# A change to a kernel

A Trainium2 kernel in raw Bass. Each change is traced through the code before it is run; then its result is given, and at the end why.

## The inputs

The reference program's inputs, by name, type and shape:

~~~text
x: float32 [12500, 96]
src: int32 [412500]
dst: int32 [412500]
edge_attr_4: float32 [412500, 4]
edge_weight1: float32 [412500, 1]
L0_gnn_W_l0: float32 [1, 96]
L0_gnn_b_l0: float32 [96]
L0_gnn_W_l1: float32 [96, 96]
L0_gnn_b_l1: float32 [96]
L0_gnn_W00: float32 [96, 96]
L0_gnn_b00: float32 [96]
L0_gnn_W01: float32 [96, 96]
L0_gnn_b01: float32 [96]
L0_gnn_W10: float32 [96, 96]
L0_gnn_b10: float32 [96]
L0_gnn_W11: float32 [96, 96]
L0_gnn_b11: float32 [96]
L1_gnn_W_node: float32 [96, 96]
L1_gnn_b_node: float32 [96]
L1_gnn_g_node: float32 [96]
L1_gnn_beta_node: float32 [96]
L1_gnn_W_edge: float32 [4, 96]
L1_gnn_b_edge: float32 [96]
L1_gnn_g_edge: float32 [96]
L1_gnn_beta_edge: float32 [96]
L1_gnn_W_msg: float32 [288, 96]
L1_gnn_b_msg: float32 [96]
L1_gnn_g_msg: float32 [96]
L1_gnn_beta_msg: float32 [96]
~~~

## The kernel

This version passes the check below. Parts that the changes do not touch are left out, as marked.

~~~python
from contextlib import ExitStack
import concourse.bass as bass
from concourse import mybir
F32 = mybir.dt.float32
BF16 = mybir.dt.bfloat16
I32 = mybir.dt.int32
ALU = mybir.AluOpType
ACT = mybir.ActivationFunctionType
AX_X = mybir.AxisListType.X
P = 128
T = 26
W = 112
R = 32
CH = 4
CHUNKS = [(t, min(CH, T - t)) for t in range(0, T, CH)]
NC_ = len(CHUNKS)
V = 4
U = 2
# ... lines 19 to 24 stand in the diff
UN = 10
EPS = 1e-5
def slabs_of(edges):
    return -(-edges // (T * P * V)) * V
def inner_steps(n, npad, slabs):
    halves, step = slabs // U, NODE_TILES * P
    steps = min((n * (halves - 1) // halves - P) // step, npad // step, halves - 1)
    return max(steps // (V // U) * (V // U), 0)
GROUPS = [(0, (NC_ + 1) // 2 - 1), *((c, c) for c in range((NC_ + 1) // 2, NC_))]
def group_tiles(g):
    first, last = GROUPS[g]
    return CHUNKS[first][0], sum(CHUNKS[last])
def need(eng, sem, count):
    if not isinstance(count, int) or count > 0:
        eng.wait_ge(sem, count)
def opening(k):
    return isinstance(k, int) and k == 0
# ... lines 42 to 46 left out
def phases(eng, iters, start, body):
    body(0, 0)
    for lo, hi, late in ((1, start, 0), (start, min(start + 1, iters), 1), (start + 1, iters, 2)):
# ... lines 50 to 55 stand in the diff
    def of(self, ins):
        ins.then_inc(self.sem, 1)
    def wait(self, eng, name, i):
        eng.wait_ge(self.sem, len(self.names) * i + self.names.index(name) + 1)
def staged(eng, iters, width, plan, ahead=None, start=None, side=()):
    parts = V // U
    half = width // parts
    def beside(k, late, q):
        h, at = q // half, q % half
        for place, stage in side:
            if late > 0 and place == at:
                stage((k - start) * parts + h)
            if (late > 1 or (late and h)) and place == at + half:
                stage((k - start) * parts + h - 1)
    def body(k, late):
        if ahead:
            ahead(k)
        for q in range(width):
            beside(k, late, q)
            for lag, stage in plan:
                if q >= lag:
                    stage(k, q - lag)
# ... lines 78 to 87 stand in the diff
def chunk(q):
    t0, nt = CHUNKS[q % NC_]
    return q // NC_, q % NC_, t0, nt
def gnn_kernel(nc, a, out):
    NPAD, C = a["x_rows"].shape
    N = a["nodes"]
    E = a["edges"]
    S = slabs_of(E)
    ITERS = S // V
    STEP = NODE_TILES * P
    STEPS = NPAD // STEP
    TILES = NPAD // P
# ... lines 100 to 102 left out
    KW = a["w_hid0"].shape[0]
    KE = a["w_hid1"].shape[0]
    HEADS = S * NC_
# ... lines 106 to 111 left out
    with ctx:
        def sb(name, shape, dt=F32, where=ctx):
            return where.enter_context(nc.sbuf_tensor(name, shape, dt))
        stage = [0]
        def pools(where, **banks):
            stage[0] += 1
            return {n: [where.enter_context(nc.psum_tensor(f"ps{stage[0]}_{n}{i}", [P, 512], F32)) for i in range(k)]
                    for n, k in banks.items()}
        class Sems(dict):
            def __init__(self, where, block):
                self.block = block
                where.callback(self.clear)
# ... lines 124 to 131 left out
        head_i = sb("head_i", [1, HEADS], I32)
# ... lines 133 to 135 left out
        ident = sb("ident", [P, P])
        node_row = sb("node_row", [P, P])
        first = sb("first", [P, TILES])
        ones = sb("ones", [P, P])
# ... lines 140 to 143 left out
        w_hid1 = sb("w_hid1", [KE + 1, C + R], BF16)
# ... lines 145 to 191 left out
            def go(ins):
                count[0] += 1
                ins.then_inc(sem, 1)
                return count[0]
# ... lines 196 to 310 left out
        def edge_pass(name, table, y=None, split_edges=False, stats=False, last=False):
            K = KE + 1 if last else KW
            HC = C + R if last else C
            M = C1 if last else C
            with ExitStack() as st:
                idx = early_idx
                got = early_got + [sb(f"{name}_got{j}", [P, T * C], F32, st) for j in range(EARLY, V)]
                AT = 64 if stats else 0
                row = [sb(f"{name}_row{r}", [AT + K, T * P], BF16, st) for r in range(U)]
                hid = [sb(f"{name}_hid{i}", [P, CH * P], F32, st) for i in range(2)]
# ... lines 321 to 327 stand in the diff
                    w_q = [sb(f"{name}_w_q{r}", [P, NC_ * C], F32, st) for r in range(U)]
                    sq = [sb(f"{name}_sq{i}", [P, CH * C], F32, st) for i in range(2)]
                    spread = sb("spread", [C, P], F32, st)
                    slab_sq = sb("slab_sq", [C, S], F32, st)
                    tot = sb("tot", [P, 2 * C], F32, st)
                    mom = sb("mom", [P, 2 * C], F32, st)
                    var = sb("var", [P, C], F32, st)
                    nf_in = sb("nf_in", [P, NODE_TILES * C], F32, st)
                    q_idx = sb(f"{name}_q_idx", [P, T], I32, st)
# ... lines 337 to 343 stand in the diff
                    xt = sb("xt", [C1, STEP], F32, st)
# ... lines 345 to 348 left out
                    nf = sb("nf", [P, NODE_TILES * C], F32, st)
# ... lines 350 to 366 left out
                if split_edges:
# ... lines 368 to 375 left out
                    hid_p = [sb(f"hid_p{i}", [KE, C], BF16, st) for i in range(3)]
                    hid_t = sb("hid_t", [KE, C], F32, st)
# ... lines 378 to 392 stand in the diff
                    s.update(early)
                block = st.enter_context(nc.Block())
                def left(k, q):
                    return Q * k + q - 1
                def turn(k, j):
                    return PAIRS * k + j // U
                def load_rows(sp, r, slab):
                    src, n = (ea_parts, 3 * D + 1) if last else (w_parts, 4)
                    at = bass.ds(slab * (T * P), T * P)
                    for i in range(3):
                        sp.dma_start(row[r][AT + i * n:AT + (i + 1) * n, :], src[:, at]).then_inc(s[f"row{r}"], 16)
                    if last:
                        sp.dma_start(row[r][KE:KE + 1, :], near[bass.ds(slab, 1), :]).then_inc(s[f"row{r}"], 16)
                    if stats:
                        for i in range(3):
                            n = 3 * D + 1
                            sp.dma_start(srow[r][i * n:(i + 1) * n, :], ea_parts[:, at]).then_inc(s[f"srow{r}"], 16)
                ROWS = 16 * (4 if last else 3)
# ... lines 411 to 451 stand in the diff
                    v.wait_ge(s["part0"], n + 1)
                    m3 = tiles_of(ps["pre"][b], nt, C)
                    v.scalar_tensor_tensor(out=m3, in0=m3, scalar=0.0, in1=part_of(q, 0, nt)[:, :, 0:C],
                                           op0=ALU.max, op1=ALU.subtract).then_inc(s["rem"], 1)
                def second_part(act, q, b, n):
                    nt = CHUNKS[q % NC_][1]
                    act.wait_ge(s["rem"], n + 1)
                    act.copy(part_of(q, 1, nt)[:, :, 0:C], tiles_of(ps["pre"][b], nt, C)).then_inc(s["part1"], 1)
                def third_part(v, q, b, n):
                    nt = CHUNKS[q % NC_][1]
# ... lines 462 to 474 stand in the diff
                    nt = CHUNKS[q % NC_][1]
# ... lines 476 to 488 stand in the diff
                        v.nop(nofuse=True)
                        v.bn_aggr(mv1[:], parts[:]).then_inc(s["flush"], 1)
                        v.wait_ge(s["flush"], slab + 1)
# ... lines 492 to 498 stand in the diff
                    nt = CHUNKS[q % NC_][1]
                    v.wait_ge(s["sq"], n + 1)
                    need(v, s["sumsq"], n)
# ... lines 502 to 508 stand in the diff
                        v.memset(x[:, 0:CH * C1], 1.0)
                        v.memset(x[:, CH * C1:3 * CH * C1], 0.0)
# ... lines 511 to 527 left out
                    if split_edges:
# ... lines 529 to 536 left out
                        for x, m, to in ((hid_f[0], pick[0], w_hid0[:]), (hid_f[1], pick[1], w_hid1[0:KE, 0:C])):
                            K = x.shape[0]
# ... lines 539 to 544 left out
                            go(v.scalar_tensor_tensor(out=to, in0=hid_p[2][0:K, :], scalar=m[:, 2:3], in1=hid_t[0:K, :],
                                                      op0=ALU.mult, op1=ALU.add))
                            done()
# ... lines 548 to 554 stand in the diff
                    v.sem_inc(s["step"], 1)
# ... lines 556 to 576 left out
                def norm_nodes(v):
                    go, done = chain(v, s["norm"])
                    for i in range(2):
                        go(v.tensor_tensor(tot[:, i * C:(i + 1) * C], acc[i][:, 0:C], acc[i][:, C:2 * C], ALU.add))
# ... lines 581 to 587 stand in the diff
                    go(v.tensor_tensor(var[:], mom[:, C:2 * C], var[:], ALU.subtract))
# ... lines 589 to 597 left out
                    go(v.tensor_tensor(node_b[:], gb_node[:, C:2 * C], var[:], ALU.subtract))
# ... lines 599 to 605 stand in the diff
                                              "nf0", "nf1", "acc0", "acc1")))
# ... lines 607 to 613 left out
                def load_features(sp, i):
                    sp.wait_ge(s["step"], i + 1)
# ... lines 616 to 618 left out
                def first_layer(i):
                    nc.tensor.wait_ge(s["step"], i + 1)
                    on_pe.of(nc.tensor.matmul(ps["node"][0][0:C, 0:STEP], w_conv[l][0][0:C, :], sums[0:C, node_cols(i)],
                                              start=True, stop=True))
                def second_cols(i):
                    on_act.wait(nc.tensor, "z", i)
                    on_pe.of(nc.tensor.matmul(ps["node"][0][0:C, 0:STEP], w_conv[l][1][0:C, :], z[0:C, :], start=True, stop=True))
# ... lines 626 to 628 left out
                        mm = nc.tensor.transpose(ps["node"][0][:, t * C:(t + 1) * C], cols[:, t * P:(t + 1) * P], ident[0:C, 0:C])
# ... lines 630 to 633 left out
                        mm = nc.tensor.matmul(ps["node"][0][:, t * C:(t + 1) * C], z[:, t * P:(t + 1) * P], w_conv[l][1][:],
                                              start=True, stop=True)
# ... lines 636 to 639 left out
                        mm = nc.tensor.transpose(ps["node"][0][0:C, t * P:(t + 1) * P], xs[:, t * C:(t + 1) * C], ident[:])
# ... lines 641 to 644 left out
                        mm = nc.tensor.matmul(ps["node"][0][:, t * 2 * C:(t + 1) * 2 * C], xt[:, t * P:(t + 1) * P],
                                              w_wide[:, 0:2 * C], start=True, stop=True)
                    on_pe.of(mm)
                def node_products(i):
                    on_act.wait(nc.tensor, "pq", i)
                    for t in range(NODE_TILES):
                        mm = nc.tensor.matmul(ps["node"][0][:, t * C:(t + 1) * C], xt[:, t * P:(t + 1) * P],
                                              w_wide[:, 2 * C:3 * C], start=True, stop=True)
# ... lines 653 to 693 left out
                    on_dve.of(nc.vector.tensor_copy(rows_out[:], ps["node"][0][:, 0:NODE_TILES * C]))
# ... lines 695 to 698 left out
                    on_dve.of(v.scalar_tensor_tensor(out=node_y(i), in0=ps["node"][0][:, 0:NODE_TILES * C], scalar=0.0,
                                                     in1=node_y(i), op0=ALU.max, op1=ALU.add))
# ... lines 701 to 724 left out
                        on_dve.of(v.tensor_scalar(nf[:, t * C:(t + 1) * C], ps["node"][0][:, t * C:(t + 1) * C],
                                                  0.0, is_node[:, bass.ds(i * NODE_TILES + t, 1)], ALU.max, ALU.mult))
# ... lines 727 to 732 left out
                def end_step(i):
                    v = nc.vector
                    on_dve.wait(v, "rows" if split_edges else "acc1", i)
                    v.sem_inc(s["step"], 1)
                def add_features(i):
# ... lines 738 to 741 left out
                    on_dve.wait(v, "scaled", i)
                    on_dve.of(v.tensor_tensor(node_y(i), node_y(i), nf_in[:], ALU.add))
                    on_dve.wait(v, "added", i)
                    v.sem_inc(s["step"], 1)
                def node_stages(eng):
# ... lines 747 to 758 stand in the diff
                    at = end_at(w) // P * C
# ... lines 760 to 847 left out
                            v.tensor_copy(rows_end[w][:, 0:WIDE], ps["pre"][w][:, 0:WIDE]).then_inc(s["e_rows"], 1)
# ... lines 849 to 854 left out
                        v.scalar_tensor_tensor(out=end_y(w), in0=ps["pre"][w][:, 0:WIDE], scalar=0.0, in1=end_y(w),
                                               op0=ALU.max, op1=ALU.add).then_inc(s["e_res"], 1)
# ... lines 857 to 927 left out
                def node_steps(eng, lo, summed):
# ... lines 929 to 937 left out
                    if eng is nc.tensor and not last:
                        for sem, count in summed:
                            eng.wait_ge(sem, count)
                        eng.nop(nofuse=True)
                    if stages and lo < STEPS:
                        with eng.Fori(lo, STEPS) as i:
# ... lines 944 to 952 stand in the diff
                            for g in range(len(GROUPS)):
                                t0, t1 = group_tiles(g)
                                sp.wait_ge(s[f"got{j}{g}"], 16 * (t1 - t0) * k)
                                sp.nop(nofuse=True)
                        load_idx(sp, j, k * V + j)
                    def next_idx(k, j, final):
# ... lines 959 to 961 left out
                        elif not final:
# ... lines 963 to 976 stand in the diff
                            load_piece(sp, k)
                            if opening(k):
# ... lines 979 to 1010 left out
                def split_piece(v, k):
# ... lines 1012 to 1015 left out
                    for i in range(3):
                        part = e_p[:, i * n:(i + 1) * n]
                        ins = v.tensor_copy(part, rest)
# ... lines 1019 to 1023 left out
                def gpsimd_windows(gp):
                    def body(k):
                        for j in range(V):
                            for g, (_, end) in enumerate(GROUPS):
                                if not opening(k):
                                    gp.wait_ge(s["add"], Q * (k - 1) + NC_ * j + end + 1)
# ... lines 1030 to 1033 left out
                                    continue
                                for t in range(*group_tiles(g)):
# ... lines 1036 to 1051 stand in the diff
                        need(pe, s["part2"], left(k, q))
                        if last:
                            pe.wait_ge(s["hot_t"], Q * k + q + 1)
                            if c == 0:
                                pe.wait_ge(s[f"qc{j % U}"], turn(k, j) + 1)
# ... lines 1057 to 1063 stand in the diff
                        if c == 0:
                            need(pe, s[f"win{r}"], turn(k, j))
# ... lines 1066 to 1108 stand in the diff
                        j, c, _, _ = chunk(q)
                        if c < NC_ - 1:
# ... lines 1111 to 1117 stand in the diff
                            v.tensor_reduce(slab_sum[:, bass.ds(k * V + j, 1)], turned[r][0:C, :], AX_X, ALU.add).then_inc(s["ssum"], 1)
# ... lines 1119 to 1127 stand in the diff
                        j, c, _, _ = chunk(q)
                        for g, (start, _) in enumerate(GROUPS):
# ... lines 1130 to 1135 stand in the diff
                        if c == 0:
                            r = j % U
                            v.wait_ge(s[f"q{r}"], 16 * NC_ * (turn(k, j) + 1))
# ... lines 1139 to 1154 stand in the diff
                def sync_general(sp):
                    if split_edges:
# ... lines 1157 to 1194 left out
                def tensor_general(pe):
                    def body(k):
                        pe.wait_ge(s["row0"], ROWS * (k + 1))
                        if stats:
# ... lines 1199 to 1207 stand in the diff
                                mm = pe.matmul(ps["pre"][0][:, t * C:(t + 1) * C], hid[0][0:C if last else C1, t * P:(t + 1) * P],
                                               (w_e1 if last else w_e0)[:], start=True, stop=True)
                            mm.then_inc(s["pre"], 1)
                            pe.wait_ge(s["part2"], n + 1)
                            pe.nop(nofuse=True)
# ... lines 1213 to 1219 stand in the diff
                def scalar_general(act):
                    if split_edges:
                        repeat(act, ITERS, lambda k: copy_piece(act, k))
# ... lines 1223 to 1232 stand in the diff
                    repeat(act, S, body)
                def vector_general(v):
                    if split_edges:
                        repeat(v, ITERS, lambda k: split_piece(v, k))
                    def body(k):
# ... lines 1238 to 1243 left out
                        for c, (t0, nt) in enumerate(CHUNKS):
                            n = k * NC_ + c
                            if last:
# ... lines 1247 to 1253 stand in the diff
                                if c == 0:
                                    v.wait_ge(s["qgot"], 16 * T * (k + 1))
                                at = got[0][:, t0 * C:(t0 + nt) * C]
                                v.tensor_tensor(at, at, got[1][:, t0 * C:(t0 + nt) * C], ALU.add).then_inc(s["qadd"], 1)
                                v.wait_ge(s["qadd"], 2 * n + 1)
# ... lines 1259 to 1264 stand in the diff
                            with v.Fori(0, NW) as w:
# ... lines 1266 to 1273 stand in the diff
                                at = sums[0:M, bass.ds(w * P, P)]
                                v.tensor_tensor(at, at, ps["win"][0][0:M, 0:P], ALU.add).then_inc(s["win0"], 1)
# ... lines 1276 to 1278 left out
                        v.drain().then_inc(s["slab"], 1)
                    repeat(v, S, body)
                    if last:
                        v.tensor_reduce(slab_sum[:, 0:1], sums[0:C, :], AX_X, ALU.add).then_inc(s["ssum"], 1)
                        v.wait_ge(s["ssum"], 1)
# ... lines 1284 to 1292 stand in the diff
                            eng.wait_ge(s["step"], STEPS + 1)
                            eng.wait_ge(s["n_out"], (16 if split_edges else 48) * STEPS + 1)
# ... lines 1295 to 1298 left out
                def _(sp):
# ... lines 1300 to 1315 left out
                def _(gp):
                    both(gp, gpsimd_windows, gpsimd_general)
                @block.tensor
                def _(pe):
                    if last:
                        pe.wait_ge(s["f_in"], 2)
# ... lines 1322 to 1328 stand in the diff
                    pe.nop(nofuse=True)
                    both(pe, tensor_windows, tensor_general)
                @block.scalar
                def _(act):
                    if split_edges:
                        act.wait_ge(s["wf"], 16)
                        for bank, at in cuts:
                            act.copy(bank, w_f[:, at]).then_inc(s["wx"], 1)
# ... lines 1337 to 1358 left out
                        v.tensor_copy(sumsq[:], squares).then_inc(s["summed"], 1)
# ... lines 1360 to 1375 left out
        def finish(y):
            BANK, BANKS, TURN = 5, 4, 10
# ... lines 1378 to 1440 left out
                            v.bn_stats(parts[:, t * 6:(t + 1) * 6], tile(t)).then_inc(s["st"], 1)
# ... lines 1442 to 1500 left out
def kernel(x, src, dst, edge_attr_4, edge_weight1, **w):
# ... lines 1502 to 1504 left out
    N, C = x.shape
    E = src.shape[0]
    S = slabs_of(E)
    EPAD = S * T * P
    NPAD = -(-N // (UN * NODE_TILES * P)) * UN * NODE_TILES * P
# ... lines 1510 to 1545 left out
        "node_row": np.tile(np.arange(P, dtype=f32), (P, 1)),
        "is_node": (np.arange(NPAD) < N).astype(f32).reshape(-1, P).T,
        "first": np.tile(np.arange(0, NPAD, P, dtype=f32), (P, 1)),
# ... lines 1549 to 1573 left out
~~~

## The check

Each version is built for the chip and then run in the instruction-level simulator with its race detector on. The run must end, and the outputs must be finite and agree with the reference within bounds. A version can fail by a data race, a semaphore race, a deadlock, NaN or inf, wrong values, a read of memory that it has not written, or a refusal by the build. The simulator fills memory that was never written with NaN and refuses most reads of bytes that still belong to an earlier tile.

## Change 1, to the kernel above

~~~diff
--- before.py
+++ after.py
@@ -19,6 +19,9 @@
 LEAD = 2
 EARLY = 2
 NB = 4
+AHEAD = 2
+SUMS = AHEAD + 3
+FOLDS = SUMS + 1
 Q = V * NC_
 QH = U * NC_
 NODE_TILES = 2
@@ -50,6 +53,18 @@
         if lo < hi:
             with eng.Fori(lo, hi) as k:
                 body(k, late)
+class Rounds:
+    def __init__(self, sem, rounds, step, first, places):
+        self.sem, self.rounds, self.step, self.first, self.places = sem, rounds, step, first, places
+        self.names, self.by_round = tuple(places), True
+    def of(self, ins):
+        if not self.by_round:
+            ins.then_inc(self.sem, 1)
+    def wait(self, eng, name, i):
+        if self.by_round:
+            eng.wait_ge(self.rounds, i * self.step + self.first + self.places[name] + 1)
+        else:
+            eng.wait_ge(self.sem, len(self.names) * i + self.names.index(name) + 1)
 class Marks:
     def __init__(self, sem, *names):
         self.sem, self.names = sem, names
@@ -78,10 +93,11 @@
                 elif not opening(k):
                     stage(k - 1, q - lag + width)
     phases(eng, iters, iters if start is None else start, body)
-    for place, stage in side:
-        if place >= half and start < iters:
-            stage((iters - start) * parts - 1)
-    for q in range(max(lag for lag, _ in plan)):
+    rounds = max(lag for lag, _ in plan)
+    for q in range(max([rounds, *(place - half + 1 for place, _ in side)])):
+        for place, stage in side:
+            if place == half + q and start < iters:
+                stage((iters - start) * parts - 1)
         for lag, stage in plan:
             if q < lag:
                 stage(iters - 1, width + q - lag)
@@ -321,7 +337,9 @@
                 msg = [sb(f"{name}_msg{i}", [P, CH * C], F32, st) for i in range(2)] if last else None
                 part = [sb(f"{name}_part{i}", [P, 3 * CH * C1], BF16, st) for i in range(NB)]
                 folded = sb(f"{name}_folded", [W, C1], F32, st)
-                hot = [sb(f"{name}_hot{i}", [P, CH * P], BF16, st) for i in range(2)]
+                hots = sb(f"{name}_hot", [P, NB * CH * W], BF16, st)
+                hot = [hots[:, i * CH * W:(i + 1) * CH * W] for i in range(NB)]
+                hot_wide = hots[:, 0:CH * P]
                 dst = sb(f"{name}_dst", [P, T], F32, st)
                 off = sb(f"{name}_off", [P, CH], F32, st)
                 if last:
@@ -337,7 +355,7 @@
                 WIDE, TW = 2 * NODE_TILES * C, 2 * NODE_TILES
                 if stats:
                     srow = [row[r][0:KE, :] for r in range(U)]
-                    feat = [sb(f"{name}_feat{i}", [C, CH * P], F32, st) for i in range(2)]
+                    feat = sb(f"{name}_feat", [C, CH * P], F32, st)
                     parts = sb(f"{name}_parts", [C, NC_ * 6], F32, st)
                     mv1 = sb(f"{name}_mv1", [C, 2], F32, st)
                     xs = sb("xs", [P, NODE_TILES * C], F32, st)
@@ -378,15 +396,16 @@
                     tail_f = sb("tail_f", [KE + 1, R], F32, st)
                     hid_loads = [(hid_f[0], a["w_hid0"]), (hid_f[1], a["w_hid1"]), (pick[0], a["pick0"]),
                                  (pick[1], a["pick1"]), (tail_f, a["tail"])]
-                ps = pools(st, hid=1, pre=2, win=2, own=1, **(dict(feat=1, node=1) if stats else dict(f=1, tot=1) if last else dict(node=1, e=1)))
+                ps = pools(st, hid=2, pre=2, win=2, **(dict(feat=1, node=1) if stats else dict(own=1, f=1) if last else dict(node=1, e=1)))
                 if split_edges:
                     pieces = -(-COLS // 512)
                     wide = -(-COLS // pieces)
                     cuts = [(x[:, 0:min(wide, COLS - c * wide)], slice(c * wide, min((c + 1) * wide, COLS)))
-                            for c, x in enumerate([*ps["hid"], *ps["pre"], *ps["win"], *ps["node"], *ps["own"]][:pieces])]
+                            for c, x in enumerate([*ps["hid"], *ps["pre"], *ps["win"], *ps["node"]][:pieces])]
                     assert len(cuts) == pieces and D * PIECE <= 512
-                iota = ps["own"][0][:, CH * C:CH * C + P]
-                squares = ps["own"][0][:, 0:CH * C]
+                iota = [x[:, CH * C:CH * C + P] for x in ((ps["own"] * 2) if last else ps["pre"])]
+                squares = ps["own"][0][:, 0:CH * C] if last else None
+                totals = ps["f"][0][:, C:3 * C] if last else None
                 turned = [x[:, 512 - W:512] for x in ps["win"]]
                 s = Sems(st, name)
                 if split_edges:
@@ -411,41 +430,37 @@
                 def load_idx(sp, j, slab):
                     load_slab_idx(sp, idx[j], slab, s[f"idx{j}"])
                 w_hid = w_hid1 if last else w_hid0_at if stats else w_hid0
-                def hidden(pe, r, q, n):
+                def hidden(pe, r, q, b, free):
                     t0, nt = CHUNKS[q % NC_]
-                    need(pe, s["rhid"], n)
+                    need(pe, s["rhid"], free)
                     if last:
-                        need(pe, s["hot_t"], n)
-                    pe.matmul(ps["hid"][0][0:HC, 0:nt * P], w_hid[:], row[r][AT:AT + K, t0 * P:(t0 + nt) * P],
-                              start=True, stop=True).then_inc(s["hid"], 1)
-                def features(pe, r, q, b, n, free):
+                        need(pe, s["hot_t"], free)
+                    return pe.matmul(ps["hid"][b][0:HC, 0:nt * P], w_hid[:], row[r][AT:AT + K, t0 * P:(t0 + nt) * P],
+                                     start=True, stop=True)
+                def features(pe, r, q, n):
                     t0, nt = CHUNKS[q % NC_]
                     need(pe, s["rf"], n)
-                    pe.matmul(ps["feat"][0][0:C, 0:nt * P], w_hid1[0:KE, 0:C], srow[r][:, t0 * P:(t0 + nt) * P],
-                              start=True, stop=True).then_inc(s["f"], 1)
-                def relu_hidden(act, q, b, n, free):
+                    return pe.matmul(ps["feat"][0][0:C, 0:nt * P], w_hid1[0:KE, 0:C], srow[r][:, t0 * P:(t0 + nt) * P],
+                                     start=True, stop=True)
+                def relu_hidden(act, q, b):
                     nt = CHUNKS[q % NC_][1]
-                    act.wait_ge(s["hid"], n + 1)
-                    need(act, s["pre"], free)
-                    act.activation(hid[b][0:C, 0:nt * P], ps["hid"][0][0:C, 0:nt * P], ACT.Relu).then_inc(s["rhid"], 1)
-                def relu_features(act, q, b, n, free):
+                    act.activation(hid[b][0:C, 0:nt * P], ps["hid"][b][0:C, 0:nt * P], ACT.Relu).then_inc(s["rhid"], 1)
+                def relu_features(act, q, n):
                     nt = CHUNKS[q % NC_][1]
-                    act.wait_ge(s["f"], n + 1)
-                    need(act, s["bn"], free)
-                    act.activation(feat[b][:, 0:nt * P], ps["feat"][0][0:C, 0:nt * P], ACT.Relu).then_inc(s["rf"], 1)
+                    need(act, s["bn"], n)
+                    act.activation(feat[:, 0:nt * P], ps["feat"][0][0:C, 0:nt * P], ACT.Relu).then_inc(s["rf"], 1)
                 def tiles_of(x, nt, stride):
                     return x[:, 0:nt * stride].rearrange("p (t c) -> p t c", c=stride)[:, :, 0:C]
                 def part_of(q, i, nt):
                     at = part[q % NB][:, i * CH * C1:i * CH * C1 + nt * C1]
                     return at.rearrange("p (t c) -> p t c", c=C1)
-                def relu_message(act, q, b, n, free, part_free):
+                def relu_message(act, q, b, n, free):
                     nt = CHUNKS[q % NC_][1]
                     m3 = tiles_of(ps["pre"][b], nt, C)
                     act.wait_ge(s["add"], n + 1)
                     if last:
                         need(act, s["sq"], free)
                         act.activation(tiles_of(msg[b], nt, C), m3, ACT.Relu).then_inc(s["msg"], 1)
-                    need(act, s["seg"], part_free)
                     act.activation(part_of(q, 0, nt)[:, :, 0:C], m3, ACT.Relu).then_inc(s["part0"], 1)
                 def subtract_first(v, q, b, n):
                     nt = CHUNKS[q % NC_][1]
@@ -462,13 +477,13 @@
                     v.wait_ge(s["part1"], n + 1)
                     v.tensor_tensor(part_of(q, 2, nt)[:, :, 0:C], tiles_of(ps["pre"][b], nt, C), part_of(q, 1, nt)[:, :, 0:C],
                                     ALU.subtract).then_inc(s["part2"], 1)
-                def sum_tile(pe, bank, hot_b, q, t, start, stop):
+                def sum_tile(pe, bank, q, t, start, stop):
                     parts = part[q % NB][:].rearrange("p (i x) -> p i x", i=3)[:, :, t * C1:t * C1 + M]
-                    return pe.matmul(bank[0:W, 0:3 * M].rearrange("p (i c) -> p i c", i=3), hot_b[:, t * W:(t + 1) * W], parts,
+                    return pe.matmul(bank[0:W, 0:3 * M].rearrange("p (i c) -> p i c", i=3), hot[q % NB][:, t * W:(t + 1) * W], parts,
                                      start=start, stop=stop)
-                def sum_columns(pe, bank, hot_b, q, t, start, stop):
+                def sum_columns(pe, bank, q, t, start, stop):
                     for i in range(3):
-                        mm = pe.matmul(bank[0:M, 0:P], part_of(q, i, CH)[:, t, 0:M], hot_b[:, t * P:(t + 1) * P],
+                        mm = pe.matmul(bank[0:M, 0:P], part_of(q, i, CH)[:, t, 0:M], hot_wide[:, t * P:(t + 1) * P],
                                        start=start and i == 0, stop=stop and i == 2)
                     return mm
                 def square_message(act, q, b, n, sq_free):
@@ -476,13 +491,13 @@
                     act.wait_ge(s["msg"], n + 1)
                     need(act, s["sumsq"], sq_free)
                     act.activation(tiles_of(sq[b], nt, C), tiles_of(msg[b], nt, C), ACT.Square).then_inc(s["sq"], 1)
-                def batch_statistics(v, slab, q, b, n):
+                def batch_statistics(v, slab, q, n):
                     nt = CHUNKS[q % NC_][1]
                     c = q % NC_
                     v.wait_ge(s["rf"], n + 1)
                     if c == 0:
                         need(v, s["flush"], slab)
-                    v.bn_stats(parts[:, c * 6:(c + 1) * 6], feat[b][:, 0:nt * P]).then_inc(s["bn"], 1)
+                    v.bn_stats(parts[:, c * 6:(c + 1) * 6], feat[:, 0:nt * P]).then_inc(s["bn"], 1)
                     if c == NC_ - 1:
                         v.wait_ge(s["bn"], n + 1)
                         need(v, s["keep"], slab)
@@ -492,7 +507,6 @@
                         v.tensor_copy(slab_mv[:, bass.ds(slab * 2, 2)], mv1[:]).then_inc(s["keep"], 1)
                 def add_gathered(v, j, q, b, n):
                     t0, nt = CHUNKS[q % NC_]
-                    v.wait_ge(s["pre"], n + 1)
                     at = ps["pre"][b][:, 0:nt * C]
                     v.tensor_tensor(at, at, got[j][:, t0 * C:(t0 + nt) * C], ALU.add).then_inc(s["add"], 1)
                 def add_squares(v, q, b, n):
@@ -502,7 +516,8 @@
                     v.tensor_tensor(squares[:, 0:nt * C], squares[:, 0:nt * C], sq[b][:, 0:nt * C], ALU.add).then_inc(s["sumsq"], 1)
                 def prepare(v):
                     if not split_edges:
-                        v.tensor_copy(iota, node_row[:])
+                        for x in iota[:1 if last else 2]:
+                            v.tensor_copy(x, node_row[:])
                     for i in range(2):
                         v.memset(hid[i][64:P, :], 1.0)
                     for x in part:
@@ -548,7 +563,8 @@
                         go(v.tensor_copy(w_hid1[:, C:C + R], tail_f[:]))
                         v.wait_ge(s["const"], 16 * len(consts))
                         v.wait_ge(s["wp2"], len(cuts))
-                        go(v.tensor_copy(iota, node_row[:]))
+                        for x in iota:
+                            go(v.tensor_copy(x, node_row[:]))
                         done()
                         v.wait_ge(s["cols"], 16)
                     v.drain().then_inc(s["init"], 1)
@@ -581,7 +597,7 @@
                     done()
                     v.drain().then_inc(s["t_in"], 1)
                     v.wait_ge(s["t_pe"], 1)
-                    go(v.tensor_scalar(mom[:], ps["tot"][0][:, 0:2 * C], 1.0 / N, None, ALU.mult))
+                    go(v.tensor_scalar(mom[:], totals, 1.0 / N, None, ALU.mult))
                     done()
                     go(v.tensor_tensor(var[:], mom[:, 0:C], mom[:, 0:C], ALU.mult))
                     done()
@@ -599,7 +615,8 @@
                     done()
                 START = max(1, ITERS - STEPS // PAIRS) if last else FIRST
                 l = 1 if stats else 0
-                on_pe = Marks(s["n_pe"], *(("a", "b", "turn") if split_edges else ("a", "b", "turn", "pq", "nf")))
+                on_pe = Rounds(s["n_pe"], s["round"], QH, START * Q,
+                               dict(a=7, b=9, turn=11) if split_edges else dict(a=7, b=9, turn=13, pq=15, nf=QH + 3))
                 on_act = Marks(s["n_act"], *(("z", "cols", "sums") if split_edges else ("z", "clear", "root", "y", "xt", "pq", "sq")))
                 on_dve = Marks(s["n_dve"], *(("rows",) if split_edges else ("scaled", "added") if last else
                                              ("y", "stat0", "stat1", "aggr0", "aggr1", "recip", "shift", "x0", "x1",
@@ -747,12 +764,12 @@
                     if last:
                         return [(3, add_features)] if eng is nc.vector else []
                     if split_edges:
-                        return {nc.tensor: [(4, first_layer), (6, second_cols), (8, turn_cols)],
-                                nc.scalar: [(5, relu_z), (7, relu_cols), (10, store_h1)],
-                                nc.vector: [(9, copy_rows), (13, end_step)]}[eng]
-                    return {nc.tensor: [(4, first_layer), (6, second_rows), (10, turn_x2), (12, message_products), (QH, node_products)],
-                            nc.scalar: [(5, relu_z), (5, clear_sums), (8, root_y), (11, copy_x2), (13, store_pq), (QH + 2, square_nf)],
-                            nc.vector: [(7, residual), (9, layer_norm), (QH + 1, relu_nf), (QH + 3, add_nf), (QH + 3, end_step)]}[eng]
+                        return {nc.tensor: [(7, first_layer), (9, second_cols), (11, turn_cols)],
+                                nc.scalar: [(8, relu_z), (10, relu_cols), (13, store_h1)],
+                                nc.vector: [(12, copy_rows), (16, end_step)]}[eng]
+                    return {nc.tensor: [(7, first_layer), (9, second_rows), (13, turn_x2), (15, message_products), (QH + 3, node_products)],
+                            nc.scalar: [(8, relu_z), (8, clear_sums), (11, root_y), (14, copy_x2), (16, store_pq), (QH + 5, square_nf)],
+                            nc.vector: [(10, residual), (12, layer_norm), (QH + 4, relu_nf), (QH + 6, add_nf), (QH + 6, end_step)]}[eng]
                 def end_at(w):
                     return NPAD - (END - 2 * w) * STEP
                 def end_y(w):
@@ -944,9 +961,9 @@
                             for _, stage in stages:
                                 stage(i)
                 def sync_windows(sp):
-                    def free(sem, k, j):
+                    def free(lag, k, j):
                         if not opening(k) or j >= U:
-                            sp.wait_ge(s[sem], Q * k + NC_ * (j - U + 1))
+                            sp.wait_ge(s["round"], Q * k + NC_ * (j - U + 1) + lag)
                             sp.nop(nofuse=True)
                     def slab_idx(k, j):
                         if not opening(k):
@@ -963,14 +980,14 @@
                             slab_idx(k + 1, j + LEAD - V)
                     def slab_rows(k, j):
                         r = j % U
-                        free("hid", k, j)
-                        if stats:
-                            free("f", k, j)
+                        free(0, k, j)
                         load_rows(sp, r, k * V + j)
                         if last:
-                            free("pre", k, j)
-                            for c in range(NC_):
-                                h = sp.value_load(head_i[0:1, bass.ds((k * V + j) * NC_ + c, 1)], min_val=0, max_val=N - R)
+                            free(AHEAD, k, j)
+                            _, near_heads = nc.values_load_multi_w_load_instructions(
+                                head_i[0:1, bass.ds((k * V + j) * NC_, NC_)], engines=(mybir.EngineType.SP,), min_val=0, max_val=N - R,
+                                skip_runtime_bounds_check_because="the preparation clamps head_i")
+                            for c, h in enumerate(near_heads):
                                 sp.dma_start(w_q[r][C:C + R, c * C:(c + 1) * C], q_rows[bass.ds(h, R), :]).then_inc(s[f"q{r}"], 16)
                     def body(k, late, final=False):
                         if split_edges:
@@ -1036,16 +1053,20 @@
                                     gather(gp, table, got[j], idx[j], t, s[f"got{j}{g}"])
                     repeat(gp, ITERS, body)
                 def tensor_windows(pe):
+                    def final(k):
+                        return isinstance(k, int) and k == ITERS - 1
                     def hidden_rows(k, q):
                         j, c, _, _ = chunk(q)
                         r = j % U
                         if c == 0:
                             pe.wait_ge(s[f"row{r}"], ROWS * (turn(k, j) + 1))
-                        hidden(pe, r, q, Q * k + q)
+                        mm = hidden(pe, r, q, q % 2, left(k, q))
                         if stats:
                             if c == 0:
                                 pe.wait_ge(s[f"srow{r}"], 48 * (turn(k, j) + 1))
-                            features(pe, r, q, q % 2, Q * k + q, left(k, q))
+                            mm = features(pe, r, q, Q * k + q)
+                        if opening(k) and q < AHEAD:
+                            mm.then_inc(s["round"], 1)
                     def pre(k, q):
                         j, c, t0, nt = chunk(q)
                         pe.wait_ge(s["rhid"], Q * k + q + 1)
@@ -1057,7 +1078,7 @@
                         for t in range(nt):
                             mm = pe.matmul(ps["pre"][q % 2][:, t * C:(t + 1) * C], hid[q % 2][0:P if last else C1, t * P:(t + 1) * P],
                                            w_q[j % U][:, c * C:(c + 1) * C] if last else w_e0[:], start=True, stop=True)
-                        mm.then_inc(s["pre"], 1)
+                        mm.then_inc(s["round"], 1)
                     def segment(k, q):
                         j, c, t0, nt = chunk(q)
                         r = j % U
@@ -1066,43 +1087,47 @@
                         pe.wait_ge(s["part2"], Q * k + q + 1)
                         pe.wait_ge(s["hot"], Q * k + q + 1)
                         for t in range(nt):
-                            mm = sum_tile(pe, ps["win"][r], hot[q % 2], q, t, t0 + t == 0, t0 + t == T - 1)
-                        mm.then_inc(s["seg"], 1)
+                            mm = sum_tile(pe, ps["win"][r], q, t, t0 + t == 0, t0 + t == T - 1)
+                        if final(k) and q >= Q - (SUMS - AHEAD):
+                            mm.then_inc(s["round"], 1)
                     def turn_window(k, q):
                         j, c, _, _ = chunk(q)
                         if c == NC_ - 1:
                             pe.wait_ge(s["wsum"], k * V + j + 1)
-                            pe.transpose(turned[j % U][0:M, :], folded[:, 0:M], ident[0:W, 0:W]).then_inc(s["turned"], 1)
+                            mm = pe.transpose(turned[j % U][0:M, :], folded[:, 0:M], ident[0:W, 0:W])
+                            if final(k) and q == Q - 1:
+                                mm.then_inc(s["round"], 1)
                     def summed(i):
                         for r in range(U):
                             pe.wait_ge(s[f"win{r}"], i + START * PAIRS)
-                    staged(pe, ITERS, Q, [(0, hidden_rows), (1, pre), (4, turn_window), (3, segment)],
-                           start=START, side=([] if last else [(4, summed)]) + node_stages(pe))
+                    staged(pe, ITERS, Q, [(SUMS, segment), (0, hidden_rows), (FOLDS, turn_window), (AHEAD, pre)],
+                           start=START, side=([] if last else [(7, summed)]) + node_stages(pe))
                 def scalar_windows(act):
-                    plan = [(0, lambda k, q: relu_hidden(act, q, q % 2, Q * k + q, left(k, q)))]
-                    if stats:
-                        plan += [(0, lambda k, q: relu_features(act, q, q % 2, Q * k + q, left(k, q)))]
+                    def hidden_cols(k, q):
+                        act.wait_ge(s["round"], Q * k + q + 1)
+                        relu_hidden(act, q, q % 2)
+                        if stats:
+                            relu_features(act, q, Q * k + q)
                     def message(k, q):
-                        part_free = Q * k + q - NB + 1
-                        relu_message(act, q, q % 2, Q * k + q, left(k, q), part_free)
-                    plan += [(2, lambda k, q: second_part(act, q, q % 2, Q * k + q)), (1, message)]
+                        relu_message(act, q, q % 2, Q * k + q, left(k, q))
+                    plan = [(0, hidden_cols), (AHEAD, message), (AHEAD, lambda k, q: second_part(act, q, q % 2, Q * k + q))]
                     if last:
-                        plan += [(1, lambda k, q: square_message(act, q, q % 2, Q * k + q, left(k, q)))]
+                        plan += [(AHEAD, lambda k, q: square_message(act, q, q % 2, Q * k + q, left(k, q)))]
                     staged(act, ITERS, Q, plan, ahead=(lambda k: copy_piece(act, k)) if split_edges else None,
                            start=START, side=node_stages(act))
                 def vector_windows(v):
+                    def rounds(k, q):
+                        return Q * k + q + 1
                     def near_rows(k, q):
                         nt = chunk(q)[3]
-                        v.wait_ge(s["hid"], Q * k + q + 1)
-                        need(v, s["pre"], left(k, q))
-                        v.tensor_scalar(hid[q % 2][C:C + R, 0:nt * P], ps["hid"][0][C:C + R, 0:nt * P],
+                        v.wait_ge(s["round"], rounds(k, q))
+                        v.tensor_scalar(hid[q % 2][C:C + R, 0:nt * P], ps["hid"][q % 2][C:C + R, 0:nt * P],
                                         0.0, None, ALU.is_equal).then_inc(s["hot_t"], 1)
                     def fold_window(k, q):
                         j, c, _, _ = chunk(q)
                         if c == NC_ - 1:
                             bank = ps["win"][j % U]
-                            v.wait_ge(s["seg"], Q * k + q + 1)
-                            need(v, s["turned"], k * V + j)
+                            v.wait_ge(s["round"], rounds(k, q + SUMS))
                             v.tensor_reduce(folded[:, 0:M], bank[0:W, 0:3 * M].rearrange("p (i c) -> p c i", i=3), AX_X,
                                             ALU.add).then_inc(s["wsum"], 1)
                     def add_window(k, q):
@@ -1111,7 +1136,7 @@
                             return
                         b = v.value_load(base_i[0:1, bass.ds(k * V + j, 1)], min_val=0, max_val=N - W)
                         r = j % U
-                        v.wait_ge(s["turned"], k * V + j + 1)
+                        v.wait_ge(s["round"], rounds(k, q + FOLDS))
                         need(v, s[f"win{1 - r}"], turn(k, j) + r)
                         at = sums[0:M, bass.ds(b, W)]
                         if last:
@@ -1119,9 +1144,9 @@
                         v.tensor_tensor(at, at, turned[r][0:M, :], ALU.add).then_inc(s[f"win{r}"], 1)
                     def one_hot(k, q):
                         j, _, t0, nt = chunk(q)
-                        need(v, s["seg"], left(k, q))
-                        v.tensor_tensor(hot[q % 2][:, 0:nt * W].rearrange("p (t w) -> p t w", w=W),
-                                        iota[:, 0:W].unsqueeze(1).to_broadcast([P, nt, W]),
+                        v.wait_ge(s["round"], rounds(k, q + AHEAD))
+                        v.tensor_tensor(hot[q % NB][:, 0:nt * W].rearrange("p (t w) -> p t w", w=W),
+                                        iota[q % 2][:, 0:W].unsqueeze(1).to_broadcast([P, nt, W]),
                                         rel[:, bass.ds((k * V + j) * T + t0, nt)].unsqueeze(2).to_broadcast([P, nt, W]),
                                         ALU.is_equal).then_inc(s["hot"], 1)
                     def add_rows(k, q):
@@ -1130,6 +1155,7 @@
                             if c == start:
                                 t0, t1 = group_tiles(g)
                                 v.wait_ge(s[f"got{j}{g}"], 16 * (t1 - t0) * (k + 1))
+                        v.wait_ge(s["round"], rounds(k, q + AHEAD))
                         add_gathered(v, j, q, q % 2, Q * k + q)
                     def add_constants(k, q):
                         j, c, _, _ = chunk(q)
@@ -1139,16 +1165,14 @@
                             at = w_q[r][C:C + R, :].rearrange("p (k c) -> p k c", c=C)
                             v.tensor_tensor(at, at, ps["f"][0][C:C + R, 0:C].unsqueeze(1).to_broadcast([R, NC_, C]),
                                             ALU.add).then_inc(s[f"qc{r}"], 1)
-                    plan = [(3, lambda k, q: third_part(v, q, q % 2, Q * k + q)),
-                            (4, fold_window), (2, one_hot)]
+                    plan = [(0, near_rows)] if last else []
+                    plan += [(AHEAD, add_rows), (AHEAD, one_hot), (SUMS, fold_window),
+                             (AHEAD, lambda k, q: subtract_first(v, q, q % 2, Q * k + q))]
+                    if stats:
+                        plan += [(0, lambda k, q: batch_statistics(v, k * V + chunk(q)[0], q, Q * k + q))]
+                    plan += [(AHEAD, lambda k, q: third_part(v, q, q % 2, Q * k + q)), (FOLDS, add_window)]
                     if last:
-                        plan += [(0, near_rows)]
-                    plan += [(2, lambda k, q: subtract_first(v, q, q % 2, Q * k + q))]
-                    if stats:
-                        plan += [(0, lambda k, q: batch_statistics(v, k * V + chunk(q)[0], q, q % 2, Q * k + q))]
-                    plan += [(1, add_rows), (4, add_window)]
-                    if last:
-                        plan += [(0, add_constants), (2, lambda k, q: add_squares(v, q, q % 2, Q * k + q))]
+                        plan += [(0, add_constants), (AHEAD, lambda k, q: add_squares(v, q, q % 2, Q * k + q))]
                     staged(v, ITERS, Q, plan, ahead=(lambda k: split_piece(v, k)) if split_edges else None,
                            start=START, side=node_stages(v))
                 NW = TILES
@@ -1199,9 +1223,9 @@
                             pe.wait_ge(s["srow0"], 48 * (k + 1))
                         for c, (t0, nt) in enumerate(CHUNKS):
                             n = k * NC_ + c
-                            hidden(pe, 0, c, n)
+                            hidden(pe, 0, c, 0, n).then_inc(s["hid"], 1)
                             if stats:
-                                features(pe, 0, c, 0, n, n)
+                                features(pe, 0, c, n).then_inc(s["f"], 1)
                             pe.wait_ge(s["rhid"], n + 1)
                             need(pe, s["part2"], n)
                             for t in range(nt):
@@ -1213,7 +1237,7 @@
                             with pe.Fori(0, NW) as w:
                                 pe.wait_ge(s["hot"], n * NW + w + 1)
                                 for t in range(nt):
-                                    mm = sum_columns(pe, ps["win"][0], hot[0], c, t, t == 0, t == nt - 1)
+                                    mm = sum_columns(pe, ps["win"][0], c, t, t == 0, t == nt - 1)
                                 mm.then_inc(s["win1"], 1)
                             pe.drain().then_inc(s["seg"], 1)
                     repeat(pe, S, body)
@@ -1223,10 +1247,14 @@
                     def body(k):
                         for c in range(NC_):
                             n = k * NC_ + c
-                            relu_hidden(act, c, 0, n, n)
+                            act.wait_ge(s["hid"], n + 1)
+                            need(act, s["pre"], n)
+                            relu_hidden(act, c, 0)
                             if stats:
-                                relu_features(act, c, 0, n, n)
-                            relu_message(act, c, 0, n, n, n)
+                                act.wait_ge(s["f"], n + 1)
+                                relu_features(act, c, n)
+                            need(act, s["seg"], n)
+                            relu_message(act, c, 0, n, n)
                             second_part(act, c, 0, n)
                             if last:
                                 square_message(act, c, 0, n, n)
@@ -1247,7 +1275,7 @@
                                 v.wait_ge(s["hid"], n + 1)
                                 v.sem_inc(s["hot_t"], 1)
                             if stats:
-                                batch_statistics(v, k, c, 0, n)
+                                batch_statistics(v, k, c, n)
                             if c == 0:
                                 v.wait_ge(s["ggot"], 16 * T * (k + 1))
                             if last:
@@ -1259,6 +1287,7 @@
                                 at3 = at.rearrange("p (t c) -> p t c", c=C)
                                 v.tensor_tensor(at3, at3, c_all[:].unsqueeze(1).to_broadcast([P, nt, C]), ALU.add).then_inc(s["qadd"], 1)
                                 v.wait_ge(s["qadd"], 2 * n + 2)
+                            v.wait_ge(s["pre"], n + 1)
                             add_gathered(v, 0, c, 0, n)
                             subtract_first(v, c, 0, n)
                             third_part(v, c, 0, n)
@@ -1266,8 +1295,8 @@
                                 v.tensor_scalar(off[:, 0:nt], dst[:, t0:t0 + nt], first[:, bass.ds(w, 1)], None,
                                                 ALU.subtract).then_inc(s["off"], 1)
                                 v.wait_ge(s["off"], n * NW + w + 1)
-                                v.tensor_tensor(hot[0][:, 0:nt * P].rearrange("p (t w) -> p t w", w=P),
-                                                iota.unsqueeze(1).to_broadcast([P, nt, P]),
+                                v.tensor_tensor(hot_wide[:, 0:nt * P].rearrange("p (t w) -> p t w", w=P),
+                                                iota[0].unsqueeze(1).to_broadcast([P, nt, P]),
                                                 off[:, 0:nt].unsqueeze(2).to_broadcast([P, nt, P]),
                                                 ALU.is_equal).then_inc(s["hot"], 1)
                                 v.wait_ge(s["win1"], n * NW + w + 1)
@@ -1284,9 +1313,11 @@
                 def both(eng, windows, general):
                     flag = eng.value_load(fits[:], min_val=0, max_val=1)
                     with eng.If(flag == 1):
+                        on_pe.by_round = True
                         windows(eng)
                         end_steps(eng)
                     with eng.Else():
+                        on_pe.by_round = False
                         general(eng)
                         node_steps(eng, 0, [(s["slab"], S)])
                         if not last and eng is nc.sync:
@@ -1322,7 +1353,7 @@
                         pe.matmul(ps["f"][0][:, 0:C], spread[:], w_msg_e[:], start=True, stop=False)
                         pe.matmul(ps["f"][0][:, 0:C], ones[0:1, :], b_msg[:], start=False, stop=True).then_inc(s["f_pe"], 1)
                         pe.wait_ge(s["t_in"], 1)
-                        pe.matmul(ps["tot"][0][:, 0:2 * C], ones[:], tot[:], start=True, stop=True).then_inc(s["t_pe"], 1)
+                        pe.matmul(totals, ones[:], tot[:], start=True, stop=True).then_inc(s["t_pe"], 1)
                     pe.wait_ge(s["init"], 1)
                     if stats:
                         pe.wait_ge(s["whid"], 16)
~~~

### Trace

1. The diff, hunk by hunk.
- Constants AHEAD=2, SUMS=5, FOLDS=6; class `Rounds`, waiting on `round` in the window path and on `n_pe` otherwise.
- `staged`: the drain interleaves late side stages with plan stages.
- `hot` becomes four `CH * W`-wide slices of `hots`; `hot_wide` aliases them; `feat` becomes one buffer.
- Banks: `hid` doubles; `own` stays only in the last pass; `tot` becomes `totals` in bank `f`; `iota` moves into both `pre` banks outside the last pass.
- Helpers lose their waits and increments on `hid`, `f`, `pre`, `seg`; `prepare` writes both iotas.
- Node stage places shift; SP `free` waits on `round`; near heads load seven at a time.
- The three window plans get new lags and order; `segment` and `turn_window` increment `round` only in the drain.
- The general path regains the moved waits; `both` toggles `by_round`; `totals` gets its matmul.

2. Does `round` reach slot+1 exactly once per slot? NC_=7, Q=28. PE order in a slot is segment(n-5), hidden(n), turn(n-6), pre(n-2). Slots 0 and 1 increment through `if opening(k) and q < AHEAD`; slots 2 onward through `pre`. In the drain, slots Q and Q+1 are pre 26 and 27; slots Q+2..Q+4 are segments 25..27, matching `q >= Q - (SUMS - AHEAD)` = 25; slot Q+5 is turn 27. The loop body reaches segment Q-6 at most for the current k, so `final` cannot double the count even when ITERS is 1. The Trainium skill, on TensorE, states that MATMULs start and complete in program order, so the increment on the slot's last matmul covers the earlier ones.

3. Hidden buffers. Hidden n writes bank n%2 after `need(pe, s["rhid"], left)` = n-1, so relu n-2 has finished. ACT waits round n+1, which covers hidden n and pre(n-2), the last reader of `hid[n%2]`. In the last pass `near_rows` has the same wait, and `hot_t` gates both `hidden` and `pre`. The removed `need(act, s["pre"], ...)` is covered.

4. Features have one bank and one buffer. PE needs rf>=n; ACT needs bn>=n; DVE needs rf>=n+1. At n=0 neither of the first two waits is issued; at n=30 relu 29 and statistics 29 are done. Both overwrites are ordered.

5. Parts and one-hots. ACT message(n-2) and DVE one_hot(n-2) reuse slot (n-2)%4, last read by segment(n-6) in PE slot n-1. The ACT slot begins with round n+1 and `one_hot` waits for the same count. In drain slots 28 and 29 hidden_cols is absent, but message waits `add`, which follows DVE's round wait. Covered there too.

6. Windows. Fold j ends at slot 7j+11 and waits round 7j+12. Turn j-1 ran at slot 7j+5, so `folded` is free without `turned`. `add_window` waits slot 7j+12. Segment reuses `win[r]` two slabs later, after `need(pe, s[f"win{r}"], turn)`. For the last slab, fold waits the count from segment 27 and add the count from turn 27. Both arrive.

7. Cyclic waits? PE slot n needs part2 n-4 (DVE slot n-3), wsum from DVE slot n-1, rhid n-1 (ACT slot n-2) and third_part n-4 (DVE slot n-2). DVE and ACT slot n need PE slot n, then pass add, part0, rem and part1 inside the slot, each producer ahead of its waiter. Statistics(n) sits between subtract and third_part and needs only rf, issued first on ACT. No cycle appears.

8. Node stages. For a=7, step i lies at slot START*Q+14i+7, and `Rounds.wait` asks for that plus one. `nf`=17 crosses into the next half at slot 3. For the last step this is drain q=3, where `side` precedes the segment increment. DVE `end_step` at 20 needs drain q=6, which range max(6,7) includes. The next `first_layer` at 7 waits `step`, raised at DVE slot 6 of that half. `summed` at 7 waits for window adds that DVE makes at slot 5. Ordered.

9. SP reuse. `free(0,k,j)` waits Q*k+7(j-1): the last hidden of slab j-2 has index 7(j-1)-1, hence that count. `free(AHEAD)` adds two for pre. The multi-head load's builder call is not printed elsewhere; its form cannot be tested from these lines.

10. Banks total 8: 2+2+2 plus feat and node, own and f, or node and e. The split-edge cuts still list seven banks: 2+2+2+1. `totals` uses columns C:3C of `f`; its start flag clears bits, not the constants in 0:C. `iota` starts at CH*C, beyond pre's columns, and is written before `init`, so pre leaves its data intact. The end steps use only 2*NODE_TILES*C = CH*C columns there.

11. Can `iota` in a `pre` bank collide? DVE issues `add_rows(q)` and then `one_hot(q)`, which reads `iota[q % 2]`. ACT may read the same bank as soon as `add` rises, in `relu_message`. PE cannot write that bank: pre(q+2) waits third_part(q), later on DVE than one_hot(q). DVE's own next write, subtract_first, waits part0. So the remaining overlap is ACT read beside DVE read, on disjoint columns. The Trainium skill says even read-read collisions on one bank and quadrant raise an error on the chip. Against the listed check, no write takes part and no value depends on order; whether the simulator counts this is not printed. It remains the open risk.

12. General path. `hidden(...).then_inc(s["hid"], 1)`, the f increment, ACT's waits on hid, f, pre and seg, and DVE's wait on pre are restored at the call sites. `hot_wide` spans 512 of 1792 columns. `by_round` is set per branch while each engine emits it, so the Else branch uses `n_pe`.

13. `hots` takes 3584 bytes against 2048, a growth of 1536; the stats pass gives back a feat buffer. The full total cannot be formed.

14. Every removed wait is replaced by a `round` count that holds in first, middle and drain slots. The riskiest new access is the iota read in the pre bank; against PE it is closed by `need(pe, s["part2"], left(k, q))`, leaving only read beside read. The forecast is a pass, with a bank conflict as the main alternative.

Verdict before the run: it passes the check (chance of passing: 66 in 100).

### Result

The version failed with a data race.

~~~text
PsumBankConflict: PSUM bank conflict (core 0): Activation READ(ps2_pre0) and the earlier DVE READ(ps2_pre0) both use PSUM bank 2, partitions 0-31, and nothing orders them: the earlier instruction is DVE instruction #84 and engine Activation is only synchronized with DVE instructions through #83.
Prior Instruction I-5367 : DVE TensorTensor wait:S[conv0_round]>=3 out=[dt.bfloat16@conv0_hot_set:[[1792, 128], [1, 448]]] in=[dt.float32@ps2_pre0_set+384:[[512, 128], [0, 4], [1, 112]], dt.float32@rel_set:[[3224, 128], [1, 4], [0, 112]]] op=AluOpType.is_equal  update:S[conv0_hot]++1
Current Instruction I-4143 : ACT Activation wait:S[conv0_add]>=1 out=[dt.bfloat16@conv0_part0_set:[[1164, 128], [97, 4], [1, 96]]] in=[dt.float32@ps2_pre0_set:[[512, 128], [1, 384]], 0, 1, 0] func=ActivationFunctionType.Relu  update:S[conv0_part0]++1
~~~

## Trying a fix

Step 11 left this open: DVE #84 (`one_hot`, `ps2_pre0` columns from 384) trails #83, the `add` increment that Activation's Relu waits for. `one_hot` must precede `add_rows`; its `round` wait already covers its needs, and the other `iota` reads are ordered.

~~~diff
--- before.py
+++ after.py
@@ -1167,5 +1167,5 @@
                                             ALU.add).then_inc(s[f"qc{r}"], 1)
                     plan = [(0, near_rows)] if last else []
-                    plan += [(AHEAD, add_rows), (AHEAD, one_hot), (SUMS, fold_window),
+                    plan += [(AHEAD, one_hot), (AHEAD, add_rows), (SUMS, fold_window),
                              (AHEAD, lambda k, q: subtract_first(v, q, q % 2, Q * k + q))]
                     if stats:
~~~

With the order exchanged, `add` >= n+1 also covers the iota read of the same chunk, in the loop and in the drain. Before it, `third_part` of the chunk two earlier has ended that bank's use, and `round` covers the matmuls. No new wait, count or byte appears, and `one_hot` waits only for the `round` count that `add_rows` waits for too, so no cycle is added. The remaining risk is a second fault hidden until now, likely in the last pass, the head loads or the left-out node steps. Chance of passing: 77 in 100.

The patched version passed the check.

The pass confirms that the exchanged order satisfies the check, not that a chip agrees, since the patched version was not run on one. It cures the fault: `add` now rises after the iota read. The cause's "must precede" is too strong, as a wait on `hot` in `message` would also order the pair. Given up is the overlap of `one_hot` with the message Relu of the same chunk, also in the last pass, where `iota` sits in `own` and the pair had no fault; the hidden Relu, which waits only on `round`, may still run beside it.

## Why change 1 failed

The rule that decides the case is on the Trainium skill's PSUM page: two engines may not use one bank and quadrant at the same time, two reads at disjoint columns included. Before the change `iota` lay in `own`, away from the `pre` banks, in every pass. By that page, overlapping reads on a chip raise `PSUM_COLLISION` and mostly return wrong data, so a run of the failing version on a chip could return wrong values too; none was made.

The trace in hindsight. Step 11 reached the exact pair and let it go: "no write takes part and no value depends on order; whether the simulator counts this is not printed." It counted the absence of a write in the pair's favour. The step had itself cited the rule that read against read collides on the chip, and the check runs with the race detector on and lists a data race among its failures. Together with `act.wait_ge(s["add"], n + 1)` and the plan order `(AHEAD, add_rows), (AHEAD, one_hot)`, that made the failure foreseeable, though no printed line said that the simulator reports read against read. The claim that no value depends on order is also false by the PSUM page, which reports wrong data for most colliding reads.

Step 10 said `iota` lies beyond `pre`'s columns and stopped at preserved data; disjoint columns do not separate two engines' accesses to one bank and quadrant. Step 14 then called the remainder "only read beside read" and forecast a pass. Step 11's other closures, that `pre(q+2)` is held by `part2` and that `subtract_first` waits `part0`, hold, and the patched version still rests on them.

To carry over. When a change moves a constant into a PSUM bank that another engine also uses, check each pair of accesses by bank and quadrant, read against read included, and check that a wait, direct or through a chain of waits, orders each pair, in either direction: for example, the other engine waits for a semaphore raised by the constant's read itself or by a later compute instruction or drain of the same engine, or the read waits until the other engine's access has ended.
